# Expert GEMM split into two 64-row PE tiles with separate PSUM banks, the last rank moved to another bank, and a residual add done in halves

A Trainium2 kernel in raw Bass, reviewed for correctness before it was run.

## The reference

~~~python
import numpy as np
import jax
import jax.numpy as jnp
def _softmax(x, axis=-1):
    return jax.nn.softmax(x, axis=axis)
def _gelu(x):
    return jax.nn.gelu(x, approximate=True)
def _silu(x):
    return jax.nn.silu(x)
def _sigmoid(x):
    return jax.nn.sigmoid(x)
def _layernorm(x, axis=-1, eps=1e-05):
    m = jnp.mean(x, axis=axis, keepdims=True)
    v = jnp.var(x, axis=axis, keepdims=True)
    return (x - m) / jnp.sqrt(v + eps)
def _scatter_add(tgt, idx, src, axis=0):
    return tgt.at[idx].add(src)
def _segment_sum(src, seg, n):
    return jax.ops.segment_sum(src, seg, n)
kernel_name = 'mk_adaln_ffn_d1_seqx_r2_c54201'
def setup_inputs(seed: int=0):
    np.random.seed(seed)
    _w = jnp.asarray
    def _rec_inputs():
        import jax
        import jax.numpy as jnp
        _rk = jax.random.key(seed)
        x = -0.000125 + 0.9999 * jax.random.normal(jax.random.fold_in(_rk, 1), (8, 512, 1024), jnp.float32)
        _lenS = 512 - jax.random.randint(jax.random.fold_in(_rk, 7), (8,), 0, max(1, 512 // 4) + 1, jnp.int32)
        _lenS2 = 512 - jax.random.randint(jax.random.fold_in(_rk, 8), (8,), 0, max(1, 512 // 4) + 1, jnp.int32)
        cond_2048 = 0.000782532 + 0.100527 * jax.random.normal(jax.random.fold_in(_rk, 11), (8, 1024), jnp.float32)
        return (x, cond_2048)
    x, cond_2048 = _rec_inputs()
    def _L0_cond_setup():
        import jax, jax.numpy as jnp
        import numpy as np
        key = jax.random.key(seed)
        k1, k2, k3 = jax.random.split(key, 3)
        B, L, D, K = (4, 2048, 1024, 4)
        x = jax.random.normal(k1, (B, L, D), dtype=jnp.float32)
        w = jax.random.normal(k2, (K, 1, D), dtype=jnp.float32) * 0.1
        b = jax.random.normal(k3, (D,), dtype=jnp.float32) * 0.1
        return {'x': x, 'w': w, 'b': b}
    _L0_cond_all = _L0_cond_setup()
    _L0_cond_in = {k: v for k, v in _L0_cond_all.items() if k in ('b',)}
    del _L0_cond_all
    def _L0_ffn_setup():
        import jax, jax.numpy as jnp
        import numpy as np
        B, S, H, E = (2, 2048, 1024, 8)
        key = jax.random.key(seed)
        k1, k2, k3 = jax.random.split(key, 3)
        x = jax.random.normal(k1, (B, S, H), dtype=jnp.float32)
        w_router = jax.random.normal(k2, (E, H), dtype=jnp.float32) * (1.0 / np.sqrt(H))
        w_experts = jax.random.normal(k3, (E, H, H), dtype=jnp.float32) * (1.0 / np.sqrt(H))
        return {'x': x, 'w_router': w_router, 'w_experts': w_experts}
    _L0_ffn_all = _L0_ffn_setup()
    _L0_ffn_in = {k: v for k, v in _L0_ffn_all.items() if k in ('w_router', 'w_experts')}
    del _L0_ffn_all
    return {'x': x, 'cond_2048': cond_2048, 'L0_cond_b': _L0_cond_in['b'], 'L0_ffn_w_router': _L0_ffn_in['w_router'], 'L0_ffn_w_experts': _L0_ffn_in['w_experts']}
def reference(x, cond_2048, L0_cond_b, L0_ffn_w_router, L0_ffn_w_experts):
    import jax
    import jax.numpy as jnp
    def _L0_cond_ref(x, w, b):
        import jax, jax.numpy as jnp
        import numpy as np
        K = w.shape[0]
        D = x.shape[-1]
        y = jax.lax.conv_general_dilated(x, w, window_strides=(1,), padding=[(K - 1, 0)], feature_group_count=D, dimension_numbers=('NWC', 'WIO', 'NWC'))
        return y + b
    def _L0_ffn_ref(x, w_router, w_experts):
        import jax, jax.numpy as jnp
        import numpy as np
        B, S, H, E = (2, 2048, 1024, 8)
        logits = jnp.einsum('bsh,eh->bse', x, w_router)
        idx = jnp.argmax(logits, axis=-1)
        all_out = jnp.einsum('bsh,efh->bsef', x, w_experts)
        out = jnp.take_along_axis(all_out, idx[:, :, None, None], axis=2)[:, :, 0, :]
        return out
    x = x + _L0_ffn_ref(_L0_cond_ref(x, cond_2048[:, None, :], L0_cond_b), L0_ffn_w_router, L0_ffn_w_experts)
    return x
_drawn_inputs = setup_inputs
def setup_inputs(seed=0):
    import zlib
    import numpy as np
    out = dict(_drawn_inputs(seed))
    spreads = {}
    factors = {}
    for name, (base, spread) in spreads.items():
        noise = np.random.default_rng([zlib.crc32(name.encode()), seed]).standard_normal(out[name].shape)
        drawn = base * np.exp(spread * noise) if base else spread * noise
        out[name] = jnp.asarray(drawn.astype(out[name].dtype))
    for name, factor in factors.items():
        out[name] = (out[name] * factor).astype(out[name].dtype)
    return out
~~~

## The kernel before

This version passed the check below.

Parts that the change does not touch are left out, as marked.

~~~python
from contextlib import ExitStack
import numpy as np
import concourse.bass as bass
from concourse import mybir
ALU = mybir.AluOpType
ACT = mybir.ActivationFunctionType
AX = mybir.AxisListType
F32 = mybir.dt.float32
F32R = mybir.dt.float32r
BF16 = mybir.dt.bfloat16
I32 = mybir.dt.int32
U32 = mybir.dt.uint32
P = 128
BATCH, SEQ, H, TAPS, EXPERTS = 8, 512, 1024, 8, 8
TOKENS = BATCH * SEQ
HC = H // P
GROUP = 2
GROUPS = BATCH // GROUP
GT = GROUP * SEQ
TPG = GT // P
TILES = TOKENS // P
HALF = 512
QUARTER = H // 4
PIECE = QUARTER // HC
NO_TOKEN = 2 * TOKENS
ROW = H + 16
HI, LO = 0, 1
PHASES = TAPS
CH = 8
SETS = H // CH
STEPS = SEQ // PHASES
SIDE = PHASES * CH
USED = SIDE - CH
LOGITS = PHASES * EXPERTS
PACK = 8
PACKS = SETS // PACK
X_RING = 8
DOUBLED = PACKS
PER_BANK = HALF // SIDE - 1
BANKS = -(-SETS // PER_BANK)
CONV_BANKS = 6
MOST_BANKS = BANKS - 4
Y_BANK = BANKS - 3
def bank_sets(n):
    return range(n * PER_BANK, min((n + 1) * PER_BANK, SETS))
ENDS = sorted({(k + 1) * PACK for k in range(PACKS)} | {bank_sets(n)[-1] + 1 for n in range(BANKS)})
def on_second_queue(n):
    return n % 2 == 1 and PACKS + X_RING <= n < GROUPS * PACKS
def sets_done(g, s):
    return g * len(ENDS) + ENDS.index(s) + 1
def pack_done(n):
    return sets_done(n // PACKS, (n % PACKS + 1) * PACK)
LAST = GROUPS - 1
FIRST = 3
MOST_SLOTS = FIRST + (TOKENS - P + EXPERTS * (P - 1)) // P
RING = 2
W_AT = [30, 34, 38, 42, 46, 50, 58, 62]
Y_AT = 54
ROUNDS = -(-(MOST_SLOTS - FIRST) // RING)
SLOTS = FIRST + ROUNDS * RING + 3
C_ONES = 0
C_FIRST = C_ONES + EXPERTS
C_BASE = C_FIRST + EXPERTS
C_EXPERT = C_BASE + EXPERTS
C_NTH = C_EXPERT + EXPERTS
C_SPLIT = C_NTH + EXPERTS
C_ZERO = C_SPLIT + TILES
C_SLOT = C_ZERO + EXPERTS
C_TOKEN = C_SLOT + SLOTS
N_CONST = C_TOKEN + TILES
N_FACTORS = CH + SETS * (PHASES + EXPERTS)
FACTOR_PACKS = [(0, 1), (1, 2), (2, 4), (4, 8), (8, PACKS)]
START_SETS = PACK // 2
START_MATMULS = 24
def constants():
# ... lines 76 to 84 left out
    tile = np.arange(TILES)
    c[:, C_TOKEN:C_TOKEN + TILES] = tile // TPG * GT + tile % TPG + PHASES * p[:, None]
    before = np.concatenate([np.triu(np.ones((P, P), np.float32), 1), np.ones((P, P), np.float32)], 1)
    c[:, N_CONST:] = np.ascontiguousarray(before.view(np.uint16)[:, 1::2]).view(np.float32)
    return c
def phase_of(row):
    return (row + 1) % PHASES
def lay_out_x(x):
    v = x.reshape(GROUPS, GROUP, STEPS, PHASES, PACKS, PACK, CH)
    v = v[:, :, :, [phase_of(r) for r in range(PHASES)]]
    cur = v.transpose(0, 4, 3, 6, 5, 1, 2)
    single = np.ascontiguousarray(cur).reshape(GROUPS * PACKS, SIDE, PACK * P)
    cur = cur.reshape(GROUPS * PACKS, PHASES, CH, PACK, GROUP, STEPS)
    both = np.ones((DOUBLED, 2, PHASES, CH, PACK, GROUP, STEPS), x.dtype)
    for n in range(DOUBLED):
        both[n, 1 - n % 2] = cur[n]
        both[n, n % 2, :PHASES - 1, :, :, :, 1:] = cur[n, :PHASES - 1, :, :, :, :-1]
        both[n, n % 2, :PHASES - 1, :, :, :, 0] = 0.0
    return both.reshape(DOUBLED, P, PACK * P), single[DOUBLED:]
def lay_out_taps(w, b):
    out = np.zeros((2, PHASES, CH, PACKS, PACK, PHASES), w.dtype)
    v = w.reshape(TAPS, PACKS, PACK, CH)
    for row in range(PHASES):
        r = phase_of(row)
        for j in range(PHASES):
            if j >= r:
                out[0, row, :, :, :, j] = v[TAPS - 1 - (j - r)].transpose(2, 0, 1)
            elif row < PHASES - 1:
                out[1, row, :, :, :, j] = v[r - j - 1].transpose(2, 0, 1)
    out[1, PHASES - 1] = b.reshape(PACKS, PACK, CH).transpose(2, 0, 1)[..., None]
    sides = np.empty_like(out)
    for n in range(PACKS):
        sides[1 - n % 2, :, :, n] = out[0, :, :, n]
        sides[n % 2, :, :, n] = out[1, :, :, n]
    return sides.reshape(P, SETS, PHASES)
def lay_out_factors(w, b, router):
    v = router.reshape(EXPERTS, SETS, CH).transpose(2, 1, 0)
    v = np.broadcast_to(v, (P // CH, CH, SETS, EXPERTS)).reshape(P, SETS, EXPERTS)
    both = np.concatenate([lay_out_taps(w, b), v], 2).reshape(P, SETS * (PHASES + EXPERTS))
    delta = np.arange(P)[:, None] % CH == np.arange(CH)
    return np.concatenate([delta.astype(w.dtype), both], 1)
def build(nc, x_both, x_t, x_rows, factors_t, experts, consts, out):
    ctx = ExitStack()
    with ctx:
        def sb(name, shape, dt=F32):
            return ctx.enter_context(nc.sbuf_tensor(name, shape, dt))
        def over(name, shape, at, dt=F32):
            return nc.alloc_sbuf_tensor_at(name, shape, dt, offset=at)
        def sem(name):
            return ctx.enter_context(nc.semaphore(name))
        y_sorted = nc.dram_tensor("y_sorted", [EXPERTS * TOKENS, ROW], F32, kind="Internal").ap()
        KB = 1024
        w_at = -(-nc.sbuf_base // 32) * 32
        w_sb = sb("w_sb", [P, HC, 2, H], F32R)
        raw_at = w_at + 64 * KB
        w_first = sb("w_first", [P, HC, H])
        row_bytes = 4 * TPG * ROW
        rows_at = raw_at + 32 * KB
        rows = [sb(f"rows{k}", [P, TPG, ROW]) for k in range(2)]
        x_at = rows_at + 2 * row_bytes
        xs = sb("xs", [P, X_RING, PACK, P])
        assert nc.sbuf_base == x_at + 4 * X_RING * PACK * P
        mats = over("mats", [P, SETS, SIDE + LOGITS], w_at)
        factors = over("factors", [P, N_FACTORS], raw_at)
        delta = factors[:, 0:CH]
        factor = factors[:, CH:].rearrange("p (s n) -> p s n", n=PHASES + EXPERTS)
        w_raw = [over(f"w_raw{k}", [P, HC, H], rows_at + k * row_bytes) for k in range(2)]
        y_cols = [over(f"y_cols{k}", [P, HC, P], raw_at + (8 + 4 * k) * KB) for k in range(RING)]
        x_row = over("x_row", [P, RING, H], raw_at + 24 * KB)
        cmp = over("cmp", [P, 3, SLOTS, EXPERTS], x_at)
        assert 32 * KB <= row_bytes
        ys = [over("ys0", [P, 2, HC, P], raw_at, F32R), over("ys1", [P, 2, HC, P], x_at + 8 * KB, F32R)]
        cst = sb("cst", [P, N_CONST + P])
        before = cst[:, N_CONST:].bitcast(BF16)
        empty = sb("empty", [P, ROW - H], I32)
        warm = sb("warm", [P, 2])
        zeros = sb("zeros", [P, P], BF16)
        part = sb("part", [P, LOGITS, BANKS])
        y_blk = [sb("y_blk0", [P, 4, HC, PIECE]), over("y_blk1", [P, 4, HC, PIECE], raw_at + 16 * KB)]
        most = sb("most", [P, LOGITS])
        logits = sb("logits", [P, TPG, EXPERTS])
        top = sb("top", [P, TPG])
        pick = sb("pick", [P, TPG, EXPERTS])
        chosen = sb("chosen", [P, TPG, EXPERTS], BF16)
        place = sb("place", [P, TPG + 1, EXPERTS])
        pos = sb("pos", [P, TPG])
        pos_i = sb("pos_i", [P, GROUPS, TPG], I32)
        per = sb("per", [P, 14, EXPERTS])
        tab = sb("tab", [P, 3, SLOTS])
        one = sb("one", [P, 8])
        tab_i = sb("tab_i", [P, 3, SLOTS], I32)
        load_f = sb("load_f", [P, EXPERTS])
        load_i = sb("load_i", [P, EXPERTS + 1], I32)
        one_i = sb("one_i", [P, 8], I32)
        lead_i = sb("lead_i", [P, FIRST], I32)
        ids_all = sb("ids_all", [P, SLOTS, 2])
        idx = sb("idx", [P, RING], I32)
        def const(at, n=EXPERTS):
            return cst[:, at:at + n]
        ps = ctx.enter_context(nc.psum_tensor("ps", [P, 8, HALF], F32))
        out_banks = [4, 0]
        out_ps = [ps[:, b:b + 2, :].rearrange("p a n -> p (a n)") for b in out_banks]
        def conv_bank(n):
            return ps[:, n % CONV_BANKS, :]
        def rank_ps(g):
            return ps[:, 6 + g % 2, 0:(TPG + 1) * EXPERTS].rearrange("p (t e) -> p t e", t=TPG + 1)
        const_in = sem("const_in")
        factors_in = [sem(f"factors_in{k}") for k in range(len(FACTOR_PACKS))]
        warm_zero = sem("warm_zero")
        mats_ready = sem("mats_ready")
        empty_ready = sem("empty_ready")
        empty_out = sem("empty_out")
        ids_put = sem("ids_put")
        x_start = sem("x_start")
        x_in = [sem(f"x_in{s}") for s in range(X_RING)]
        doubled = sem("doubled")
        conv_mm = sem("conv_mm")
        conv_out = sem("conv_out")
        part_out = sem("part_out")
        most_sum = sem("most_sum")
        logit_sum = sem("logit_sum")
        chosen_ready = sem("chosen_ready")
        ranked = sem("ranked")
        pos_ready = sem("pos_ready")
        y_out = [sem(f"y_out{n}") for n in range(2)]
        route_step = sem("route_step")
        lead_known = sem("lead_known")
        rows_ready = sem("rows_ready")
        table_ready = sem("table_ready")
        first_in = [sem(f"first_in{c}") for c in range(HC)]
        raw_in = [[sem(f"raw_in{k}_{c}") for c in range(HC)] for k in range(2)]
        w_hi = sem("w_hi")
        w_split = sem("w_split")
        y_got = [sem(f"y_got{k}") for k in range(RING)]
        idx_ready = sem("idx_ready")
        dma_allowed = sem("dma_allowed")
        x_got = [sem(f"x_got{k}") for k in range(RING)]
        y_blocks = sem("y_blocks")
        ys_hi = sem("ys_hi")
        ys_lo = sem("ys_lo")
        gemm_chunk = sem("gemm_chunk")
        res_done = sem("res_done")
        row_out = [sem(f"row_out{k}") for k in range(RING)]
        Y_GOT = 5 * 16
        def load_y(queue, row, k, column):
            src = y_sorted[bass.ds(row, P), :]
            pieces = src[:, 0:H].rearrange("(t i) (q f) -> i q t f", t=4, q=4)
            for q in range(4):
                queue.dma_start(y_blk[k][32 * q:32 * q + 32, :, :, :].rearrange("p t m f -> p t (m f)"),
                                pieces[:, q]).then_inc(y_got[k], 16)
            queue.dma_start(column.rearrange("p s n -> p (s n)"), src[:, H:H + 2]).then_inc(y_got[k], 16)
        block = ctx.enter_context(nc.Block(no_gpsimd_drain=True))
        def load_x(queue, n):
            s = n % X_RING
            if n >= X_RING:
                queue.wait_ge(conv_mm, pack_done(n - X_RING))
            if n < DOUBLED:
                queue.dma_start(xs[:, s, :, :].rearrange("p c t -> p (c t)"), x_both[n]).then_inc(x_in[s], 16)
            else:
                side = (1 - n % 2) * SIDE
                queue.dma_start(xs[side:side + SIDE, s, :, :].rearrange("p c t -> p (c t)"), x_t[n - DOUBLED]).then_inc(x_in[s], 16)
        def load_factors(queue, k):
            a, b = FACTOR_PACKS[k]
            cols = slice(0 if k == 0 else CH + a * PACK * (PHASES + EXPERTS), CH + b * PACK * (PHASES + EXPERTS))
            queue.dma_start(factors[:, cols], factors_t[:, cols]).then_inc(factors_in[k], 16)
        @block.sync
        def _(sp):
            def lead_row(n):
                return sp.value_load(lead_i[0:1, n:n + 1], min_val=0, max_val=EXPERTS * TOKENS - P)
            def chunk(e, c):
                return experts[bass.ds(e, 1), :, c, :].rearrange("e p f -> (e p) f")
            def load_lead_slot(t):
                sp.wait_ge(lead_known, t + 1)
                row = lead_row(t)
                sp.wait_ge(y_out[t % 2], (t // 2 + 1) * TPG * 16)
                load_y(sp, row, t % RING, ids_all[:, t:t + 1, :])
            def load_slot(t, k):
                row = sp.value_load(tab_i[0:1, 0, bass.ds(t, 1)], min_val=0, max_val=EXPERTS * TOKENS - P)
                load_y(sp, row, k, ids_all[:, bass.ds(t, 1), :])
            def replace_raw(t, loads):
                new = sp.value_load(tab_i[0:1, 2, bass.ds(t, 1)], min_val=0, max_val=2)
                for k in range(2):
                    with sp.If(new == k + 1):
                        nth = sp.value_load(tab_i[0:1, 1, bass.ds(t, 1)], min_val=1, max_val=EXPERTS - 1)
                        with sp.If(nth < loads - 1):
                            e = sp.value_load(load_i[0:1, bass.ds(nth + 1, 1)], min_val=0, max_val=EXPERTS - 1)
                            for c in range(HC):
                                sp.wait_ge(w_split, nth * HC + (c + 1))
                                sp.dma_start(w_raw[k][:, c, :], chunk(e, c)).then_inc(raw_in[k][c], 16)
            load_factors(sp, 0)
# ... lines 275 to 283 left out
            load_factors(sp, 4)
            for n in range(6, GROUPS * PACKS):
                if n == W_AT[0]:
                    sp.wait_ge(lead_known, 1)
# ... lines 288 to 300 left out
            sp.wait_ge(rows_ready, 1)
            sp.wait_ge(y_out[1], 2 * TPG * 16)
            for t in range(FIRST, FIRST + RING):
                sp.wait_ge(y_blocks, t - 1)
# ... lines 305 to 307 left out
            def load_raw(k):
                with sp.If(k < loads):
                    e = sp.value_load(load_i[0:1, k:k + 1], min_val=0, max_val=EXPERTS - 1)
                    for c in range(HC):
                        sp.dma_start(w_raw[k][:, c, :], chunk(e, c)).then_inc(raw_in[k][c], 16)
            def load_behind(t, k):
# ... lines 314 to 331 left out
        def _(act):
# ... lines 333 to 341 left out
            def evict(g, b):
                n = g * BANKS + b
                if b == 0 and g >= 2:
                    act.wait_ge(y_out[g % 2], TPG * 16)
                if b == 0 and g >= 1:
                    act.wait_ge(most_sum, g)
# ... lines 348 to 351 left out
                to = rows[g % 2][:, :, sets[0] * CH:(sets[0] + m) * CH].rearrange("p j (c i) -> p j c i", i=CH)
                nc.scalar.copy(part[:, :, b], conv_bank(n)[:, PER_BANK * SIDE:]).then_inc(part_out, 1)
                nc.scalar.copy(to, conv_bank(n)[:, 0:m * SIDE].rearrange("p (c j i) -> p j c i", j=PHASES, i=CH)).then_inc(conv_out, 1)
                for passed in range(g * PACKS, (g + 1) * PACKS):
                    if sets[0] < (passed % PACKS + 1) * PACK <= sets[-1] + 1 and on_second_queue(passed + X_RING):
                        load_x(act, passed + X_RING)
            def high(c, raw, arrived, count):
                act.wait_ge(arrived, count)
                nc.scalar.copy(w_sb[:, c, HI, :], raw[:, c, :]).then_inc(w_hi, 1)
            def high_y(t, k):
                act.wait_ge(y_blocks, t + 1)
                nc.scalar.copy(ys[k][:, HI, :, :].rearrange("p c s -> p (c s)"),
                               y_cols[k][:, :, :].rearrange("p c s -> p (c s)")).then_inc(ys_hi, 1)
            def high_w(t):
                new = act.value_load(tab_i[0:1, 2, bass.ds(t, 1)], min_val=0, max_val=2)
                for k in range(2):
                    with act.If(new == k + 1):
                        nth = act.value_load(tab_i[0:1, 1, bass.ds(t, 1)], min_val=1, max_val=EXPERTS - 1)
                        for c in range(HC):
                            act.wait_ge(gemm_chunk, (t - 1) * HC + (c + 1))
                            high(c, w_raw[k], raw_in[k][c], nth * 8 + 8 * (1 - k))
            for g in range(LAST):
# ... lines 374 to 376 left out
            for b in range(BANKS):
# ... lines 378 to 381 left out
                while ready and 2 * PACK * (ready[0] + 1) <= bank_sets(b)[-1] + 1:
                    act.wait_ge(conv_mm, sets_done(LAST, 2 * PACK * (ready[0] + 1)))
                    c = ready.pop(0)
                    high(c, w_first, first_in[c], 16)
            high_y(1, 1)
            act.wait_ge(gemm_chunk, HC)
            high_y(2, 0)
            high_y(FIRST, FIRST % RING)
# ... lines 390 to 399 left out
        def _(dve):
            V = nc.vector
# ... lines 402 to 411 left out
            def double(n):
                s = n % X_RING
                dve.wait_ge(x_in[s], (n // X_RING + 1) * 16)
                new, old = (1 - n % 2) * SIDE, n % 2 * SIDE
                V.tensor_copy(xs[old:old + USED, s, :, :].rearrange("p c (b t) -> p (c b) t", b=GROUP)[:, :, 1:],
# ... lines 417 to 419 left out
            def step(ins):
                steps[0] += 1
                ins.then_inc(route_step, 1)
                dve.wait_ge(route_step, steps[0])
            def sum_most(g):
                dve.wait_ge(part_out, g * BANKS + MOST_BANKS)
                V.tensor_reduce(most[:, :], part[:, :, 0:MOST_BANKS], AX.X, ALU.add).then_inc(most_sum, 1)
            def choose(g):
                def per_token(a):
                    return a.unsqueeze(2).to_broadcast([P, TPG, EXPERTS])
                def per_tile(a):
                    return a.unsqueeze(1).to_broadcast([P, TPG, EXPERTS])
                dve.wait_ge(part_out, (g + 1) * BANKS)
                flat = logits[:, :, :].rearrange("p t e -> p (t e)")
                V.tensor_reduce(flat, part[:, :, MOST_BANKS:], AX.X, ALU.add).then_inc(logit_sum, 1)
                dve.wait_ge(logit_sum, g + 1)
                dve.wait_ge(most_sum, g + 1)
                step(V.tensor_tensor(flat, flat, most[:, :], ALU.add))
                step(V.tensor_reduce(top[:, :], logits[:, :, :], AX.X, ALU.max))
# ... lines 439 to 445 left out
            def place_rows(g):
                dve.wait_ge(ranked, g + 1)
                dve.wait_ge(chosen_ready, g + 1)
                start = const(C_BASE) if g == 0 else base
                step(V.tensor_tensor(place[:, :, :], rank_ps(g), start.unsqueeze(1).to_broadcast([P, TPG + 1, EXPERTS]), ALU.add))
                step(V.tensor_tensor(pick[:, :, :], place[:, 0:TPG, :], chosen[:, :, :], ALU.mult))
                step(V.tensor_reduce(pos[:, :], pick[:, :, :], AX.X, ALU.add))
                V.tensor_copy(pos_i[:, g, :], pos[:, :]).then_inc(pos_ready, 1)
                step(V.tensor_copy(base, place[:, TPG, :]))
            count, lead, others, rest, start, n_of, flag, more, nth, tmp, tail, done, sign = (per[:, i, :] for i in range(1, 14))
            full_row = one[:, 5:6]
# ... lines 457 to 469 left out
            def next_slot(most):
# ... lines 471 to 473 left out
                step(V.tensor_scalar(one[:, 7:8], limit, full_row, -float(P), ALU.add, ALU.add))
                return one[:, 7:8]
            def second_slot():
                row = next_slot(float(2 * P))
# ... lines 478 to 510 left out
            def slot_table():
                def per_slot(a):
                    return a.unsqueeze(1).to_broadcast([P, SLOTS, EXPERTS])
                nths = const(C_SLOT, SLOTS).unsqueeze(2).to_broadcast([P, SLOTS, EXPERTS])
                late, inside, val = (cmp[:, i, :, :] for i in range(3))
# ... lines 516 to 527 left out
                step(V.tensor_reduce(tab[:, 2, :], val, AX.X, ALU.add))
                step(V.tensor_copy(tab_i[:, 1:3, :], tab[:, 1:3, :]))
                into = cmp[:, 0, 0:EXPERTS, :]
                step(V.tensor_tensor(tmp, flag, const(C_EXPERT), ALU.mult))
                step(V.tensor_tensor(into, const(C_NTH).unsqueeze(2).to_broadcast([P, EXPERTS, EXPERTS]),
                                     more.unsqueeze(1).to_broadcast([P, EXPERTS, EXPERTS]), ALU.is_equal))
                step(V.tensor_tensor(into, into, tmp.unsqueeze(1).to_broadcast([P, EXPERTS, EXPERTS]), ALU.mult))
                step(V.tensor_reduce(load_f[:, :], into, AX.X, ALU.add))
                step(V.tensor_copy(load_i[:, 0:EXPERTS], load_f[:, :]))
                step(V.tensor_scalar(one[:, 3:4], one[:, 2:3], -float(FIRST), None, ALU.add))
                step(V.tensor_scalar(one[:, 4:5], one[:, 3:4], -1.0, None, ALU.add))
                step(V.tensor_copy(one_i[:, 6:8], one[:, 3:5]))
                step(V.tensor_scalar(one_i[:, 5:6], one_i[:, 6:7], RING.bit_length() - 1, None, ALU.logical_shift_right))
                step(V.tensor_scalar(one_i[:, 3:4], one_i[:, 7:8], RING.bit_length() - 1, None, ALU.logical_shift_right))
                V.tensor_copy(one_i[:, 1:2], more[:, EXPERTS - 1:EXPERTS]).then_inc(table_ready, 1)
            def low(n, c, raw):
                dve.wait_ge(w_hi, n * HC + (c + 1))
                V.tensor_tensor(w_sb[:, c, LO, :], raw[:, c, :], w_sb[:, c, HI, :].bitcast(F32), ALU.subtract
                                ).then_inc(w_split, 1)
            def turn_blocks(t, k, nth_of_ring):
                dve.wait_ge(y_got[k], nth_of_ring * Y_GOT)
                if not (isinstance(t, int) and t < FIRST):
                    dve.wait_ge(gemm_chunk, (t - 1) * HC)
                V.transpose(y_cols[k][:, :, :].rearrange("p m (t i) -> p t m i", t=4), y_blk[k][:, :, :, :]).then_inc(y_blocks, 1)
            def low_y(t, k):
                dve.wait_ge(ys_hi, t + 1)
                V.tensor_tensor(ys[k][:, LO, :, :].rearrange("p c s -> p (c s)"),
                                y_cols[k][:, :, :].rearrange("p c s -> p (c s)"),
                                ys[k][:, HI, :, :].rearrange("p c s -> p (c s)").bitcast(F32), ALU.subtract).then_inc(ys_lo, 1)
            def residual(t, k, nth_of_ring):
                dve.wait_ge(gemm_chunk, (t + 1) * HC)
                dve.wait_ge(x_got[k], nth_of_ring * 16)
                V.tensor_tensor(x_row[:, k, :], out_ps[k], x_row[:, k, :], ALU.add).then_inc(res_done, 1)
            def low_w(t):
                new = dve.value_load(tab_i[0:1, 2, bass.ds(t, 1)], min_val=0, max_val=2)
                for k in range(2):
                    with dve.If(new == k + 1):
                        nth_load = dve.value_load(tab_i[0:1, 1, bass.ds(t, 1)], min_val=1, max_val=EXPERTS - 1)
                        for c in range(HC):
                            low(nth_load, c, w_raw[k])
            for n in range(PACKS):
                for k, (first, _) in enumerate(FACTOR_PACKS):
                    if n == first:
                        dve.wait_ge(factors_in[k], 16)
                if n == 0:
                    build_mats(0, START_SETS)
                    build_mats(START_SETS, PACK - START_SETS)
                else:
                    build_mats(n * PACK, PACK)
            dve.wait_ge(const_in, 16)
            sum_most(0)
            for g in range(1, GROUPS):
                n = g * PACKS
                for k in range(3):
                    double(n + k)
                choose(g - 1)
                for k in range(3, 6):
                    double(n + k)
                place_rows(g - 1)
                double(n + 6)
                if g == 1:
                    find_lead()
                elif g == 2:
                    second_slot()
                else:
                    third_slot()
                double(n + 7)
                for k in range(8, PACKS, 2):
                    if g == LAST:
                        low(0, k // 2 - 4, w_first)
                    if g == LAST and k == PACKS - 2:
                        dve.wait_ge(w_split, 3)
                        turn_blocks(0, 0, 1)
                    double(n + k)
                    double(n + k + 1)
                if g < LAST:
                    sum_most(g)
            low(0, 4, w_first)
            low(0, 5, w_first)
            low_y(0, 0)
            sum_most(LAST)
            low(0, 6, w_first)
            dve.wait_ge(w_split, 4)
            turn_blocks(1, 1, 1)
            choose(LAST)
            low(0, 7, w_first)
            low_y(1, 1)
            place_rows(LAST)
            turn_blocks(2, 0, 2)
            count_slots()
# ... lines 618 to 624 left out
            low_w(FIRST)
            last = dve.value_load(one_i[0:1, 3:4], min_val=0, max_val=ROUNDS - 1)
            full = dve.value_load(one_i[0:1, 5:6], min_val=0, max_val=ROUNDS)
            with dve.Fori(0, ROUNDS) as i:
                with dve.If(i < last + 1):
                    for k in range(RING):
                        t = i * RING + (FIRST + k)
# ... lines 632 to 635 left out
                        low_w(t + 1)
            with dve.If(last < full):
                residual(last * RING + (FIRST + 1), (FIRST + 1) % RING, last + ((FIRST + 1) // RING + 1))
        @block.tensor
        def _(pe):
            def conv(g, s):
                n, b = g * PACKS + s // PACK, s // PER_BANK
                if s % PACK == 0:
                    if n == 0:
                        pe.wait_ge(mats_ready, 1)
                        pe.wait_ge(x_start, 16)
                    elif g == 0:
                        pe.wait_ge(mats_ready, n + 2)
                        pe.wait_ge(x_in[n % X_RING], (n // X_RING + 1) * 16)
                    else:
                        pe.wait_ge(doubled, n - PACKS + 1)
                if g == 0 and s == START_SETS:
                    pe.wait_ge(mats_ready, 2)
                    pe.wait_ge(x_in[0], 16)
                sets = bank_sets(b)
                bank = g * BANKS + b
                if s == sets[0] and bank >= CONV_BANKS:
                    pe.wait_ge(conv_out, bank - CONV_BANKS + 1)
                k = s - sets[0]
                to = conv_bank(bank).rearrange("p (u n) -> p u n", n=SIDE)[:, k:PER_BANK + 1:PER_BANK - k, :]
                mm = nc.tensor.matmul(to, xs[:, n % X_RING, s % PACK, :], mats[:, s, :].rearrange("p (u n) -> p u n", n=SIDE),
                                      start=(s == sets[0]), stop=(s == sets[-1]), skip_group_check=True)
                if s + 1 in ENDS:
                    mm.then_inc(conv_mm, 1)
            def rank(g):
                pe.wait_ge(chosen_ready, g + 1)
                pe.wait_ge(const_in, 16)
                if g >= 2:
                    pe.wait_ge(pos_ready, g - 1)
                nc.tensor.matmul(rank_ps(g)[:, 0:TPG, :], before[:, 0:P], chosen[:, :, :], start=True, stop=False,
                                 skip_group_check=True)
                for t in range(TPG):
                    mm = nc.tensor.matmul(rank_ps(g)[:, t + 1:, :], before[:, P:],
                                          chosen[:, t, :].unsqueeze(1).to_broadcast([P, TPG - t, EXPERTS]),
                                          start=False, stop=(t == TPG - 1), skip_group_check=True)
                mm.then_inc(ranked, 1)
            pe.wait_ge(warm_zero, 1)
            for n in range(START_MATMULS):
                nc.tensor.matmul(ps[:, 7, 0:P], zeros[:, :], zeros[:, :], start=True, stop=True, skip_group_check=True)
            for g in range(GROUPS):
                for s in range(SETS):
                    if g and s == 3 * PACK:
                        rank(g - 1)
                    conv(g, s)
            def gemm(t, k, nth):
                pe.wait_ge(ys_lo, t + 1)
                if not (isinstance(t, int) and t < RING):
                    pe.wait_ge(res_done, t - 1)
                for c in range(HC):
                    if nth is None:
                        pe.wait_ge(w_split, c + 1)
                    elif c % 2 == 0 and nth is not True:
                        pe.wait_ge(w_split, nth * HC + (c + 2))
                    for a, b in ((HI, HI), (HI, LO), (LO, HI)):
                        for f in range(2):
                            mm = nc.tensor.matmul(out_ps[k][:, f * HALF:(f + 1) * HALF], ys[k][:, a, c, :],
                                                  w_sb[:, c, b, f * HALF:(f + 1) * HALF],
                                                  start=(c == 0 and (a, b) == (HI, HI)),
                                                  stop=(c == HC - 1 and (a, b) == (LO, HI)))
                    mm.then_inc(gemm_chunk, 1)
                    if nth is None and c == 2:
                        rank(LAST)
            def load_of(t):
                return pe.value_load(tab_i[0:1, 1, bass.ds(t, 1)], min_val=0, max_val=EXPERTS - 1)
            pe.wait_ge(conv_out, GROUPS * BANKS - 4)
            gemm(0, 0, None)
            pe.wait_ge(conv_out, GROUPS * BANKS)
            gemm(1, 1, True)
            gemm(2, 0, True)
            pe.wait_ge(table_ready, 1)
            last = pe.value_load(one_i[0:1, 3:4], min_val=0, max_val=ROUNDS - 1)
            full = pe.value_load(one_i[0:1, 5:6], min_val=0, max_val=ROUNDS)
            with pe.Fori(0, ROUNDS) as i:
                with pe.If(i < last + 1):
                    gemm(i * RING + FIRST, FIRST % RING, load_of(i * RING + FIRST))
                    with pe.If(i < full):
                        gemm(i * RING + (FIRST + 1), (FIRST + 1) % RING, load_of(i * RING + (FIRST + 1)))
        @block.gpsimd
        def _(pool):
            G = nc.gpsimd
            last_row = pool.alloc_register("last_row")
            last_token = pool.alloc_register("last_token")
            pool.reg_mov(last_row, EXPERTS * TOKENS - 1)
            pool.reg_mov(last_token, TOKENS - 1)
            def put_ids(g):
                G.tensor_copy(rows[g % 2][:, :, H:].bitcast(I32),
                              const(C_TOKEN + g * TPG, TPG).unsqueeze(2).to_broadcast([P, TPG, ROW - H])).then_inc(ids_put, 1)
            G.memset(empty[:, :], NO_TOKEN).then_inc(empty_ready, 1)
            pool.wait_ge(const_in, 16)
            put_ids(0)
            put_ids(1)
            def at(ap):
                return bass.IndirectOffsetOnAxis(ap=ap.bitcast(U32), axis=0)
            def scatter_y(g):
                pool.wait_ge(ids_put, g + 1)
                pool.wait_ge(conv_out, (g + 1) * BANKS)
                pool.wait_ge(pos_ready, g + 1)
                pool.sem_inc(dma_allowed, 1)
                for j in range(TPG):
                    if g < LAST - 1:
                        pool.wait_ge(conv_mm, pack_done((g + 1) * PACKS + 3 + j))
                    G.indirect_dma_start(y_sorted, at(pos_i[:, g, j:j + 1]), rows[g % 2][:, j, :], None, bounds_check=last_row,
                                         oob_is_err=False).then_inc(y_out[g % 2], 16)
            def gather_x(k, index):
                pool.sem_inc(dma_allowed, 1)
                G.indirect_dma_start(x_row[:, k, :], None, x_rows, at(index), bounds_check=last_token,
                                     oob_is_err=False).then_inc(x_got[k], 16)
            def scatter(t, k, index):
                pool.wait_ge(res_done, t + 1)
                pool.sem_inc(dma_allowed, 1)
                G.indirect_dma_start(out, at(index), x_row[:, k, :], None, bounds_check=last_token,
                                     oob_is_err=False).then_inc(row_out[k], 16)
            def look_up(t, k, nth_of_ring, looked):
                pool.wait_ge(y_got[k], nth_of_ring * Y_GOT)
                column = ids_all[:, t:t + 1, 0] if isinstance(t, int) else ids_all[:, bass.ds(t, 1), 0]
                G.tensor_copy(idx[:, k:k + 1], column.bitcast(I32)).then_inc(idx_ready, 1)
                pool.wait_ge(idx_ready, looked)
            pool.wait_ge(empty_out, 16)
            scatter_y(0)
            scatter_y(1)
            pool.wait_ge(y_out[0], TPG * 16)
            put_ids(2)
            scatter_y(2)
            pool.wait_ge(y_out[1], TPG * 16)
            put_ids(LAST)
            pool.wait_ge(w_split, HC)
            for t in range(RING):
                look_up(t, t, 1, t + 1)
                gather_x(t, idx[:, t:t + 1])
            scatter_y(LAST)
            scatter(0, 0, idx[:, 0:1])
            pool.wait_ge(row_out[0], 16)
# ... lines 773 to 796 left out
            pool.wait_ge(y_got[(FIRST + 4) % RING], (last + ((FIRST + 4) // RING + 1)) * Y_GOT)
            pool.wait_ge(x_got[FIRST % RING], (last + (FIRST // RING + 2)) * 16)
            pool.wait_ge(row_out[FIRST % RING], (last + (FIRST // RING + 1)) * 16)
            pool.wait_ge(row_out[(FIRST + 1) % RING], (full + (FIRST + 1) // RING) * 16)
def kernel(x, cond_2048, L0_cond_b, L0_ffn_w_router, L0_ffn_w_experts):
# ... lines 802 to 809 left out
    arrays = {
# ... lines 811 to 813 left out
        "factors_t": lay_out_factors(conv_w, conv_b, router),
        "experts": _np.asarray(L0_ffn_w_experts).reshape(EXPERTS, H, 4, HC, PIECE).transpose(0, 2, 4, 3, 1).reshape(EXPERTS, P, HC, H),
        "consts": constants(),
    }
    arrays = {k: _np.ascontiguousarray(v) for k, v in arrays.items()}
    nc = _bacc.Bacc("TRN2", target_bir_lowering=False, num_devices=1)
    args = [nc.dram_tensor(k, v.shape, _mybir.dt.from_np(v.dtype), kind="ExternalInput").ap() for k, v in arrays.items()]
    out = nc.dram_tensor("out", (TOKENS, H), _mybir.dt.float32, kind="ExternalOutput").ap()
    build(nc, *args, out)
    r = _run(nc, [arrays], core_ids=[0])
    return r.results[0]["out"].reshape(BATCH, SEQ, H)
~~~

## The change

Each expert matmul contracting over 128 rows becomes two matmuls over 64 rows, placed on the upper and lower row tiles of the PE array so that they can overlap. Each row tile accumulates into its own pair of PSUM banks, so a slot now holds four banks and the two ring slots fill all eight. The last rank product moves to a free convolution bank. The final chunk finishes its left half first, so that the vector engine can add that half, from both partial sums, while the right half is still being multiplied.

~~~diff
--- before.py
+++ after.py
@@ -24,8 +24,9 @@
 PIECE = QUARTER // HC
 NO_TOKEN = 2 * TOKENS
 ROW = H + 16
 HI, LO = 0, 1
+PRODUCTS = ((HI, HI), (HI, LO), (LO, HI))
 PHASES = TAPS
 CH = 8
 SETS = H // CH
 STEPS = SEQ // PHASES
@@ -181,14 +182,14 @@
         idx = sb("idx", [P, RING], I32)
         def const(at, n=EXPERTS):
             return cst[:, at:at + n]
         ps = ctx.enter_context(nc.psum_tensor("ps", [P, 8, HALF], F32))
-        out_banks = [4, 0]
-        out_ps = [ps[:, b:b + 2, :].rearrange("p a n -> p (a n)") for b in out_banks]
+        out_banks = [(4, 6), (0, 2)]
+        out_ps = [[ps[:, b:b + 2, :].rearrange("p a n -> p (a n)") for b in banks] for banks in out_banks]
         def conv_bank(n):
             return ps[:, n % CONV_BANKS, :]
         def rank_ps(g):
-            return ps[:, 6 + g % 2, 0:(TPG + 1) * EXPERTS].rearrange("p (t e) -> p t e", t=TPG + 1)
+            return ps[:, 6 + g % 2 if g < LAST else 0, 0:(TPG + 1) * EXPERTS].rearrange("p (t e) -> p t e", t=TPG + 1)
         const_in = sem("const_in")
         factors_in = [sem(f"factors_in{k}") for k in range(len(FACTOR_PACKS))]
         warm_zero = sem("warm_zero")
         mats_ready = sem("mats_ready")
@@ -222,8 +223,10 @@
         y_blocks = sem("y_blocks")
         ys_hi = sem("ys_hi")
         ys_lo = sem("ys_lo")
         gemm_chunk = sem("gemm_chunk")
+        half_out = sem("half_out")
+        res_part = sem("res_part")
         res_done = sem("res_done")
         row_out = [sem(f"row_out{k}") for k in range(RING)]
         Y_GOT = 5 * 16
         def load_y(queue, row, k, column):
@@ -554,11 +557,18 @@
                 V.tensor_tensor(ys[k][:, LO, :, :].rearrange("p c s -> p (c s)"),
                                 y_cols[k][:, :, :].rearrange("p c s -> p (c s)"),
                                 ys[k][:, HI, :, :].rearrange("p c s -> p (c s)").bitcast(F32), ALU.subtract).then_inc(ys_lo, 1)
             def residual(t, k, nth_of_ring):
+                left, right = slice(0, HALF), slice(HALF, H)
+                dve.wait_ge(half_out, t + 1)
+                dve.wait_ge(x_got[k], nth_of_ring * 16)
+                V.tensor_tensor(x_row[:, k, left], out_ps[k][0][:, left], x_row[:, k, left], ALU.add).then_inc(res_part, 1)
+                dve.wait_ge(res_part, 2 * t + 1)
+                V.tensor_tensor(x_row[:, k, left], out_ps[k][1][:, left], x_row[:, k, left], ALU.add)
                 dve.wait_ge(gemm_chunk, (t + 1) * HC)
-                dve.wait_ge(x_got[k], nth_of_ring * 16)
-                V.tensor_tensor(x_row[:, k, :], out_ps[k], x_row[:, k, :], ALU.add).then_inc(res_done, 1)
+                V.tensor_tensor(x_row[:, k, right], out_ps[k][0][:, right], x_row[:, k, right], ALU.add).then_inc(res_part, 1)
+                dve.wait_ge(res_part, 2 * t + 2)
+                V.tensor_tensor(x_row[:, k, right], out_ps[k][1][:, right], x_row[:, k, right], ALU.add).then_inc(res_done, 1)
             def low_w(t):
                 new = dve.value_load(tab_i[0:1, 2, bass.ds(t, 1)], min_val=0, max_val=2)
                 for k in range(2):
                     with dve.If(new == k + 1):
@@ -664,9 +674,11 @@
                     mm.then_inc(conv_mm, 1)
             def rank(g):
                 pe.wait_ge(chosen_ready, g + 1)
                 pe.wait_ge(const_in, 16)
-                if g >= 2:
+                if g == LAST:
+                    pe.wait_ge(conv_out, GROUPS * BANKS)
+                elif g >= 2:
                     pe.wait_ge(pos_ready, g - 1)
                 nc.tensor.matmul(rank_ps(g)[:, 0:TPG, :], before[:, 0:P], chosen[:, :, :], start=True, stop=False,
                                  skip_group_check=True)
                 for t in range(TPG):
@@ -690,22 +702,36 @@
                     if nth is None:
                         pe.wait_ge(w_split, c + 1)
                     elif c % 2 == 0 and nth is not True:
                         pe.wait_ge(w_split, nth * HC + (c + 2))
-                    for a, b in ((HI, HI), (HI, LO), (LO, HI)):
-                        for f in range(2):
-                            mm = nc.tensor.matmul(out_ps[k][:, f * HALF:(f + 1) * HALF], ys[k][:, a, c, :],
-                                                  w_sb[:, c, b, f * HALF:(f + 1) * HALF],
+                    def product(a, b, f):
+                        for s in range(2):
+                            rows_of = slice(s * SIDE, (s + 1) * SIDE)
+                            mm = nc.tensor.matmul(out_ps[k][s][:, f * HALF:(f + 1) * HALF], ys[k][rows_of, a, c, :],
+                                                  w_sb[rows_of, c, b, f * HALF:(f + 1) * HALF],
                                                   start=(c == 0 and (a, b) == (HI, HI)),
-                                                  stop=(c == HC - 1 and (a, b) == (LO, HI)))
+                                                  stop=(c == HC - 1 and (a, b) == (LO, HI)),
+                                                  tile_position=(s * SIDE, 0))
+                        return mm
+                    if c < HC - 1:
+                        for a, b in PRODUCTS:
+                            for f in range(2):
+                                mm = product(a, b, f)
+                    else:
+                        for a, b in PRODUCTS:
+                            mm = product(a, b, 0)
+                        mm.then_inc(half_out, 1)
+                        for a, b in PRODUCTS:
+                            mm = product(a, b, 1)
                     mm.then_inc(gemm_chunk, 1)
                     if nth is None and c == 2:
                         rank(LAST)
             def load_of(t):
                 return pe.value_load(tab_i[0:1, 1, bass.ds(t, 1)], min_val=0, max_val=EXPERTS - 1)
             pe.wait_ge(conv_out, GROUPS * BANKS - 4)
+            pe.wait_ge(pos_ready, LAST)
             gemm(0, 0, None)
-            pe.wait_ge(conv_out, GROUPS * BANKS)
+            pe.wait_ge(pos_ready, GROUPS)
             gemm(1, 1, True)
             gemm(2, 0, True)
             pe.wait_ge(table_ready, 1)
             last = pe.value_load(one_i[0:1, 3:4], min_val=0, max_val=ROUNDS - 1)
~~~

## The check

The check is the build for the chip, then a run in the instruction-level simulator with its race detector on. The run must end, and the outputs must be finite and agree with the reference within bounds. The ways it can end:

A. it passes
B. a data race: two accesses to the same memory (SBUF, PSUM or DRAM) that nothing orders, a PSUM bank conflict among them
C. a semaphore race: a wait that different increments can meet, or an increment or clear that is not ordered with a wait and can change what the wait sees
D. deadlock or hang: instructions wait on each other for ever, whether the build finds the cycle, the simulator stops, or the run times out
E. NaN or inf turns up in an output or on the way
F. wrong values: finite, but they differ from the reference by more than the check allows
G. a read of memory that was never written or still holds another tile's data, or an access out of bounds
H. the build refuses the kernel: no space, an operand or instruction that the hardware rules do not allow, or a check of the builder such as low-precision accumulation
I. the chip stops the program with an error

## The review, before the run

**PSUM banks, start of the GEMM.** `out_banks = [(4, 6), (0, 2)]` gives slot 0 banks 4-5 (rows 0-63) and 6-7 (rows 64-127), and slot 1 banks 0-1 and 2-3. There are 19 conv banks per group, 76 in all, placed modulo 6.
- Numbers 70 and 71 use banks 4 and 5; 72 to 75 use banks 0 to 3. `conv_out >= GROUPS * BANKS - 4` is 72, so banks 4 and 5 are evicted before `gemm(0, 0, None)`.
- Banks 6 and 7 last held `rank_ps(2)` and `rank_ps(1)`. `place_rows` reads them under a `step`, then increments `pos_ready`. The new `pe.wait_ge(pos_ready, LAST)` asks for 3, so groups 0 to 2 have been read.

**Last rank in bank 0.** It runs inside `gemm(0)` after chunk 2, while banks 4-7 are live. It waits `conv_out >= 76`, so number 72 has left bank 0. `place_rows(LAST)` uses the same `rank_ps`. `gemm(1)` overwrites bank 0 only after `pos_ready >= 4`. Its old conv wait is implied by the one in `rank(LAST)`, earlier on the same queue.

**Deadlock.**
- `rank(LAST)` needs `choose(LAST)`, which needs `part_out >= 76`. The eviction that raises `conv_out` follows immediately on ScalarE.
- Before `choose(LAST)`, VectorE needs nothing from chunk 2 or later.
- `place_rows(LAST)` comes after `low(0, 7)` and `low_y(1, 1)`. Their inputs come from ScalarE before its `gemm_chunk >= HC` wait.
- The new wait before `gemm(1)` closes no cycle.

**Row tiles.** Tile 0 writes 4/5 or 0/1 and tile 64 writes 6/7 or 2/3. Two row tiles therefore never share a bank, which the Trainium skill's page "PSUM — Partial Sum Buffer" says would collide. The position `(s * SIDE, 0)` equals the operands' start partition, 0 or 64, and the output starts at partition 0 with 128 columns.

**Accumulation flags.** Each of the four banks gets one `start` at chunk 0 (HI, HI) and one `stop` at chunk 7 (LO, HI). No `start` clears another group's bits. The left half has its `stop` before `half_out`.

**Early left half.** `half_out` is raised by the last left matmul of chunk 7. The "TensorE: Matmul & The Clock Gate" page states that matmuls complete in program order, tiled ones included, so one increment covers both tiles. VectorE then reads banks 4 and 6 while PE writes 5 and 7, or 0 and 2 against 1 and 3. Each add has one PSUM input.

**Residual counts.** `res_part` rises twice per slot. With slots in order, the waits `2 * t + 1` and `2 * t + 2` match exactly, including the conditional final slot. `half_out` rises once per GEMM against `t + 1`. VectorE waits only on its own `res_part` increments.

**Least-trusted place in ordering.** The second left add carries no semaphore. `res_done` on the fourth add must cover it for the scatter and for the next GEMM in that slot. VectorE is a strict FIFO, so the fourth completion implies the second. The passing version already relied on this kind of order on ScalarE: the `part` copy reads a conv bank, yet PE waits only for the later `conv_out`. Reads after writes inside the residual do have waits.

**Reuse.** `gemm(t)` waits `res_done >= t - 1`, so the slot's previous four banks have been drained. `gemm_chunk` still fires on the last matmul of each chunk, so overwrites of `w_sb` and `ys` stay guarded.

**Numerics.** Rows 0-63 plus rows 64-127 is the same contraction in fp32, with one extra add. The (LO, LO) term was already omitted.

**Remaining doubt.** The builder must accept float32r with `tile_position=(64, 0)` and no explicit size, and an integer times a register expression in `2 * t`. The visible old code has neither. The notes record that float32r forces the full column group, which suits 128 output columns, and state no row limit.

Chances: A 82%, B 5%, C 1%, D 2%, E 0.5%, F 2%, G 0.5%, H 6%, I 1%.
Forecast: A.

## The result

The version passed the check. It also gave the right result on a Trainium2 chip.

## An earlier try

An earlier version of this change failed with a data race:

~~~text
PsumBankConflict: PSUM bank conflict (core 0): PE WRITE(ps) and the earlier PE WRITE(ps) both use PSUM bank 5, partitions 0-31, and nothing orders them: the earlier instruction is PE instruction #565 and engine PE is only synchronized with PE instructions through #547. PSUM collision: two Tensor Engine matmuls from different row tiles (stationary operands at SBUF partitions 64 and 0, tiling mode 64x128) write the same PSUM bank quadrant (partitions 0-127 and 0-127) without ordering. The PE array runs different row tiles of one tiling mode concurrently; on trn2 this is NRT error 1004 (PSUM_COLLISION) at 4 or more fp32 columns per matmul and silently wrong sums at 1-2 columns. Order the two with a semaphore wait, or put them on different banks. (neuron-cc's scheduler fences such pairs, in a pass concourse does not run; Tile serializes the accesses to each PSUM bank.)
Prior Instruction I-4135 :  PE Matmult out=[dt.float32@ps_set+2560:[[4096, 128], [1, 512]]] in=[dt.float32r@w_sb_set+1049088:[[16384, 64], [1, 512]], dt.float32r@ys0_57_set+131072:[[2048, 64], [1, 128]]] start_tensor_calc=True stop_tensor_calc=False tile_size=(64, 128) tile_position=(64, 0) 
[cut]
~~~

From that version to this one:

~~~diff
--- before.py
+++ after.py
@@ -177,24 +177,24 @@
         load_f = sb("load_f", [P, EXPERTS])
         load_i = sb("load_i", [P, EXPERTS + 1], I32)
         one_i = sb("one_i", [P, 8], I32)
         lead_i = sb("lead_i", [P, FIRST], I32)
         ids_all = sb("ids_all", [P, SLOTS, 2])
         idx = sb("idx", [P, RING], I32)
         def const(at, n=EXPERTS):
             return cst[:, at:at + n]
         ps = ctx.enter_context(nc.psum_tensor("ps", [P, 8, HALF], F32))
-        out_banks = [4, 0]
-        out_ps = [ps[:, b:b + 2, :].rearrange("p a n -> p (a n)") for b in out_banks]
+        out_banks = [(4, 6), (0, 2)]
+        out_ps = [[ps[:, b:b + 2, :].rearrange("p a n -> p (a n)") for b in banks] for banks in out_banks]
         def conv_bank(n):
             return ps[:, n % CONV_BANKS, :]
         def rank_ps(g):
-            return ps[:, 6 + g % 2, 0:(TPG + 1) * EXPERTS].rearrange("p (t e) -> p t e", t=TPG + 1)
+            return ps[:, 6 + g % 2 if g < LAST else 0, 0:(TPG + 1) * EXPERTS].rearrange("p (t e) -> p t e", t=TPG + 1)
         const_in = sem("const_in")
         factors_in = [sem(f"factors_in{k}") for k in range(len(FACTOR_PACKS))]
         warm_zero = sem("warm_zero")
         mats_ready = sem("mats_ready")
         empty_ready = sem("empty_ready")
         empty_out = sem("empty_out")
         ids_put = sem("ids_put")
         x_start = sem("x_start")
         x_in = [sem(f"x_in{s}") for s in range(X_RING)]
@@ -218,18 +218,20 @@
         w_split = sem("w_split")
         y_got = [sem(f"y_got{k}") for k in range(RING)]
         idx_ready = sem("idx_ready")
         dma_allowed = sem("dma_allowed")
         x_got = [sem(f"x_got{k}") for k in range(RING)]
         y_blocks = sem("y_blocks")
         ys_hi = sem("ys_hi")
         ys_lo = sem("ys_lo")
         gemm_chunk = sem("gemm_chunk")
+        half_out = sem("half_out")
+        res_part = sem("res_part")
         res_done = sem("res_done")
         row_out = [sem(f"row_out{k}") for k in range(RING)]
         Y_GOT = 5 * 16
         def load_y(queue, row, k, column):
             src = y_sorted[bass.ds(row, P), :]
             pieces = src[:, 0:H].rearrange("(t i) (q f) -> i q t f", t=4, q=4)
             for q in range(4):
                 queue.dma_start(y_blk[k][32 * q:32 * q + 32, :, :, :].rearrange("p t m f -> p t (m f)"),
                                 pieces[:, q]).then_inc(y_got[k], 16)
@@ -550,21 +552,28 @@
                 if not (isinstance(t, int) and t < FIRST):
                     dve.wait_ge(gemm_chunk, (t - 1) * HC)
                 V.transpose(y_cols[k][:, :, :].rearrange("p m (t i) -> p t m i", t=4), y_blk[k][:, :, :, :]).then_inc(y_blocks, 1)
             def low_y(t, k):
                 dve.wait_ge(ys_hi, t + 1)
                 V.tensor_tensor(ys[k][:, LO, :, :].rearrange("p c s -> p (c s)"),
                                 y_cols[k][:, :, :].rearrange("p c s -> p (c s)"),
                                 ys[k][:, HI, :, :].rearrange("p c s -> p (c s)").bitcast(F32), ALU.subtract).then_inc(ys_lo, 1)
             def residual(t, k, nth_of_ring):
+                left, right = slice(0, HALF), slice(HALF, H)
+                dve.wait_ge(half_out, t + 1)
+                dve.wait_ge(x_got[k], nth_of_ring * 16)
+                V.tensor_tensor(x_row[:, k, left], out_ps[k][0][:, left], x_row[:, k, left], ALU.add).then_inc(res_part, 1)
+                dve.wait_ge(res_part, 2 * t + 1)
+                V.tensor_tensor(x_row[:, k, left], out_ps[k][1][:, left], x_row[:, k, left], ALU.add)
                 dve.wait_ge(gemm_chunk, (t + 1) * HC)
-                dve.wait_ge(x_got[k], nth_of_ring * 16)
-                V.tensor_tensor(x_row[:, k, :], out_ps[k], x_row[:, k, :], ALU.add).then_inc(res_done, 1)
+                V.tensor_tensor(x_row[:, k, right], out_ps[k][0][:, right], x_row[:, k, right], ALU.add).then_inc(res_part, 1)
+                dve.wait_ge(res_part, 2 * t + 2)
+                V.tensor_tensor(x_row[:, k, right], out_ps[k][1][:, right], x_row[:, k, right], ALU.add).then_inc(res_done, 1)
             def low_w(t):
                 new = dve.value_load(tab_i[0:1, 2, bass.ds(t, 1)], min_val=0, max_val=2)
                 for k in range(2):
                     with dve.If(new == k + 1):
                         nth_load = dve.value_load(tab_i[0:1, 1, bass.ds(t, 1)], min_val=1, max_val=EXPERTS - 1)
                         for c in range(HC):
                             low(nth_load, c, w_raw[k])
             for n in range(PACKS):
                 for k, (first, _) in enumerate(FACTOR_PACKS):
@@ -660,19 +669,21 @@
                 k = s - sets[0]
                 to = conv_bank(bank).rearrange("p (u n) -> p u n", n=SIDE)[:, k:PER_BANK + 1:PER_BANK - k, :]
                 mm = nc.tensor.matmul(to, xs[:, n % X_RING, s % PACK, :], mats[:, s, :].rearrange("p (u n) -> p u n", n=SIDE),
                                       start=(s == sets[0]), stop=(s == sets[-1]), skip_group_check=True)
                 if s + 1 in ENDS:
                     mm.then_inc(conv_mm, 1)
             def rank(g):
                 pe.wait_ge(chosen_ready, g + 1)
                 pe.wait_ge(const_in, 16)
-                if g >= 2:
+                if g == LAST:
+                    pe.wait_ge(conv_out, GROUPS * BANKS)
+                elif g >= 2:
                     pe.wait_ge(pos_ready, g - 1)
                 nc.tensor.matmul(rank_ps(g)[:, 0:TPG, :], before[:, 0:P], chosen[:, :, :], start=True, stop=False,
                                  skip_group_check=True)
                 for t in range(TPG):
                     mm = nc.tensor.matmul(rank_ps(g)[:, t + 1:, :], before[:, P:],
                                           chosen[:, t, :].unsqueeze(1).to_broadcast([P, TPG - t, EXPERTS]),
                                           start=False, stop=(t == TPG - 1), skip_group_check=True)
                 mm.then_inc(ranked, 1)
             pe.wait_ge(warm_zero, 1)
@@ -686,37 +697,46 @@
             def gemm(t, k, nth):
                 pe.wait_ge(ys_lo, t + 1)
                 if not (isinstance(t, int) and t < RING):
                     pe.wait_ge(res_done, t - 1)
                 for c in range(HC):
                     if nth is None:
                         pe.wait_ge(w_split, c + 1)
                     elif c % 2 == 0 and nth is not True:
                         pe.wait_ge(w_split, nth * HC + (c + 2))
-                    def product(a, b, f, upper):
-                        rows = slice(upper * P // 2, (upper + 1) * P // 2)
-                        return nc.tensor.matmul(out_ps[k][:, f * HALF:(f + 1) * HALF], ys[k][rows, a, c, :],
-                                                w_sb[rows, c, b, f * HALF:(f + 1) * HALF],
-                                                start=(c == 0 and (a, b) == (HI, HI) and upper == f),
-                                                stop=(c == HC - 1 and (a, b) == (LO, HI) and upper != f),
-                                                tile_position=(upper * P // 2, 0))
-                    for a, b in PRODUCTS:
-                        for cross in range(2):
-                            for upper in range(2):
-                                mm = product(a, b, upper ^ cross, upper)
+                    def product(a, b, f):
+                        for s in range(2):
+                            rows_of = slice(s * SIDE, (s + 1) * SIDE)
+                            mm = nc.tensor.matmul(out_ps[k][s][:, f * HALF:(f + 1) * HALF], ys[k][rows_of, a, c, :],
+                                                  w_sb[rows_of, c, b, f * HALF:(f + 1) * HALF],
+                                                  start=(c == 0 and (a, b) == (HI, HI)),
+                                                  stop=(c == HC - 1 and (a, b) == (LO, HI)),
+                                                  tile_position=(s * SIDE, 0))
+                        return mm
+                    if c < HC - 1:
+                        for a, b in PRODUCTS:
+                            for f in range(2):
+                                mm = product(a, b, f)
+                    else:
+                        for a, b in PRODUCTS:
+                            mm = product(a, b, 0)
+                        mm.then_inc(half_out, 1)
+                        for a, b in PRODUCTS:
+                            mm = product(a, b, 1)
                     mm.then_inc(gemm_chunk, 1)
                     if nth is None and c == 2:
                         rank(LAST)
             def load_of(t):
                 return pe.value_load(tab_i[0:1, 1, bass.ds(t, 1)], min_val=0, max_val=EXPERTS - 1)
             pe.wait_ge(conv_out, GROUPS * BANKS - 4)
+            pe.wait_ge(pos_ready, LAST)
             gemm(0, 0, None)
-            pe.wait_ge(conv_out, GROUPS * BANKS)
+            pe.wait_ge(pos_ready, GROUPS)
             gemm(1, 1, True)
             gemm(2, 0, True)
             pe.wait_ge(table_ready, 1)
             last = pe.value_load(one_i[0:1, 3:4], min_val=0, max_val=ROUNDS - 1)
             full = pe.value_load(one_i[0:1, 5:6], min_val=0, max_val=ROUNDS)
             with pe.Fori(0, ROUNDS) as i:
                 with pe.If(i < last + 1):
                     gemm(i * RING + FIRST, FIRST % RING, load_of(i * RING + FIRST))
                     with pe.If(i < full):
~~~

## Why

**Row tiles and banks.** Each chunk of `gemm` now issues matmuls from two row tiles, at rows 0 and 64. `out_banks = [(4, 6), (0, 2)]` indexes a bank pair per tile. Slot 0 uses banks 4-5 for rows 0-63 and 6-7 for rows 64-127. Slot 1 uses 0-1 and 2-3. No bank is shared by the two tiles of one GEMM, so the tiles need no order between them.

The earlier try decides this point. It kept `out_banks = [4, 0]` and let both tiles accumulate into the same bank pair, crossed by `upper ^ cross` so that the two matmuls of each pair hit different banks. The detector stopped it on bank 5: "two Tensor Engine matmuls from different row tiles". Crossing the banks in program order is not an order: bank 5 passes from the row-64 tile of one pair straight to the row-0 tile of the next with no wait between. That tool text also shows float32r built with `tile_size=(64, 128) tile_position=(64, 0)`.

**Rank bank.** Using banks 6-7 for GEMM 0 forced the last rank out of bank 7. It runs after chunk 2, while banks 4-7 hold open sums. Left in bank 7, its `start=True` would have cleared the written bits there, and chunk 3 would have overwritten the partial sum outside the rank's 72 columns and added to the rank's counts inside them (the Trainium skill, "PSUM — Partial Sum Buffer"); not run. It is now in bank 0, whose last convolution is number 72 of 76. `pe.wait_ge(conv_out, GROUPS * BANKS)` inside `rank` waits until that bank is evicted, and covers banks 1-3 for GEMM 1 too.

**Handing bank 0 to GEMM 1.** `pe.wait_ge(pos_ready, GROUPS)` is the load-bearing one of the two new `pos_ready` waits. VectorE reads the last rank in `place_rows(LAST)`, which stands after `low_y(1, 1)` in its queue. So `ys_lo >= 2`, which GEMM 1 also waits for, would not protect that read. Keeping only the old `conv_out` wait would have let GEMM 1 write bank 0 under the reader; not run.

The other new `pos_ready` wait, `pe.wait_ge(pos_ready, LAST)`, is less critical. `low_y(0, 0)` stands after `place_rows(LAST - 1)` in VectorE's queue, so `ys_lo >= 1` seems to imply it.

**No cycle.** On VectorE, `low(0, 7)` and `low_y(1, 1)` stand before `place_rows(LAST)`. On PE, `rank(LAST)` stands after chunk 2 of GEMM 0, before the wait for `pos_ready` at `GROUPS`. GEMM 0 can therefore finish and `place_rows(LAST)` can get its rank before GEMM 1 needs its result.

**Early left half.** In chunk 7 all six left matmuls precede `mm.then_inc(half_out, 1)`. VectorE then reads banks 4 and 6 while PE writes 5 and 7, or 0 and 2 against 1 and 3. The increment sits on the row-64 tile and relies on in-order completion to cover the row-0 tile.

**Residual chain.** The second add of each half reads what the first wrote. `dve.wait_ge(res_part, 2 * t + 1)` and `2 * t + 2` order those pairs, with two increments per slot. The second left add has no increment. `res_done` on the fourth add covers it through VectorE's queue order, and the detector accepted that. GEMM `t` waits `res_done >= t - 1` before it reuses the slot's four banks.

**Numbers.** Each of the four banks has one `start` and one `stop` per GEMM. The two 64-row sums are added in fp32, and the outputs stayed within bounds.

**Not settled.** The step from the earlier try changed banks, rank and residual together, so no run isolates the new waits. Some `residual` call sites are left out above. No run shows how much the tiles overlap or what time was saved.

## On a chip

This version gave the right result on a Trainium2 chip. The record does not say how often it was run, and a right result does not prove that every timing is safe. `half_out` relies on tiled matmuls completing in program order, which "TensorE: Matmul & The Clock Gate" reports from traces. That VectorE may read one bank while PE writes the next rests on the PSUM page already named.

## The review in hindsight

The forecast was right. The deciding step was the bank table: "Tile 0 writes 4/5 or 0/1 and tile 64 writes 6/7 or 2/3. Two row tiles therefore never share a bank". The earlier try failed on exactly that property, so the review checked the right fact.

It also found the hand-over of bank 0: "`gemm(1)` overwrites bank 0 only after `pos_ready >= 4`". It did not say which of the two new `pos_ready` waits is needed. The one before GEMM 1 is essential, because `low_y(1, 1)` precedes `place_rows(LAST)`. The one before GEMM 0 appears implied by `ys_lo`.

The doubt about float32r with `tile_position=(64, 0)` was fair, since the old code shown had no such call. The earlier try's tool text answers it: such an instruction was built. The suspicion about the second left add was closed with the right argument, queue order on VectorE under `res_done`.

## What to carry to other kernels

When a contraction is split over row tiles of one tiling mode of the PE array, list the PSUM bank quadrants that each tile writes and require the lists to be disjoint (different banks are enough), or put a wait or an explicit drain between the tiles; crossing the banks between tiles in program order is not enough. When accumulators grow into new banks, find every other user of those banks, move any group whose start flag would fall inside an open accumulation, and check that the last reader is waited for. When half a result is released early, check that the reader's banks differ from those still being written.
